# A change to a kernel

A Trainium2 kernel in Tile. Each change is traced through the code before it is run; then its result is given, and at the end why.

## The inputs

The reference program's inputs, by name, type and shape:

~~~text
x: float32 [16, 128, 1024]
ctx_4096: float32 [16, 128, 1024]
g_xattn: float32 [1]
g_ffn: float32 [1]
L0_xattn_Wq: float32 [1024, 1024]
L0_xattn_Wk: float32 [1024, 256]
L0_xattn_Wv: float32 [1024, 256]
L0_xattn_Wo: float32 [1024, 1024]
L0_ffn_W_gate: float32 [2752, 1024]
L0_ffn_W_up: float32 [2752, 1024]
L0_ffn_W_down: float32 [1024, 2752]
~~~

## The kernel

This version passes the check below. Parts that the changes do not touch are left out, as marked.

~~~python
import math
from contextlib import ExitStack
import concourse.bass as bass
import concourse.tile as tile
from concourse import bass_isa, mybir
from concourse._compat import with_exitstack
from concourse.bass import ts
from concourse.masks import make_identity
F32 = mybir.dt.float32
F32R = mybir.dt.float32r
AF = mybir.ActivationFunctionType
ALU = mybir.AluOpType
PSUM = bass.MemoryType.PSUM
DRAM = bass.MemoryType.DRAM
P = 128
NTOK = 2048
D = 1024
KT = D // P
FF = 2752
NFT = 22
KV = 8
G = 4
HD = 32
TB = 512
ONES = 16
VW = 2 * HD + ONES
NBLK = NTOK // TB
BPB = TB // P
EPS = 1e-5
SCALE = 1.0 / math.sqrt(HD)
KQ = KT // 2
NGRP = NTOK // (2 * TB)
CHUNKS = (range(0, 8), range(8, 16), range(16, 22))
BANK = {1: "x", 2: "y", 3: "z", 4: "x", 5: "z", 6: "x", 7: "x"}
ORDER = (1, 5, 6, 2, 7, 3, 4)
FIRST = (1, 2, 5, 6, 7, 3, 4)
QUARTERS = ("m6", "m7", "m3", "m4")
LEAD = 27
RATE = 1.08
@with_exitstack
def flamingo_kernel(ctx: ExitStack, tc: tile.TileContext, x, ctxt, gx, gf, wqkv, wo, wgu, wd, out):
    nc = tc.nc
    def pool(name, side=None, space=None):
        kw = {"name": name, "bufs": 1}
        if side:
            kw["side"] = side
        if space:
            kw["space"] = space
        return tc.tile_pool(**kw)
    cst = ctx.enter_context(pool("cst", "left"))
    dr = ctx.enter_context(pool("dr", None, DRAM))
    mA = ctx.enter_context(pool("mA", "right"))
    fx = ctx.enter_context(pool("fx", "right"))
    ident = cst.tile([P, P], F32, name="ident")
    make_identity(nc, ident)
    mhalf = cst.tile([P, 1], F32, name="mhalf")
    nc.gpsimd.memset(mhalf, -0.5)
    gate = cst.tile([P, 2], F32, name="gate")
    nc.sync.dma_start(gate[:, 0:1], gx.partition_broadcast(P))
    nc.sync.dma_start(gate[:, 1:2], gf.partition_broadcast(P))
    tg = cst.tile([P, 2], F32, name="tg")
    nc.scalar.activation(tg, gate, AF.Tanh)
    qd, kd, vd = ([None] * NBLK for _ in range(3))
    for t in range(NBLK):
        qd[t] = dr.tile([KV // 2, 2, HD, 2 * G, TB], F32, name=f"qd{t}")
        kd[t] = dr.tile([2, HD, KV, TB], F32, name=f"kd{t}")
        vd[t] = dr.tile([TB, KV * VW], F32, name=f"vd{t}")
    od, rd, x1d = ([None] * (NTOK // P) for _ in range(3))
    for b in range(NTOK // P):
        od[b] = dr.tile([VW, G, KV, P], F32, name=f"od{b}")
        rd[b] = dr.tile([G, KV * P], F32, name=f"rd{b}")
        x1d[b] = dr.tile([P, D], F32, name=f"x1d{b}")
    hd = [[dr.tile([BPB, P, len(c), 2 * P], F32, name=f"hd{i}{g}") for g in range(NGRP)] for i, c in enumerate(CHUNKS)]
    yd = [[dr.tile([P, D], F32, name=f"yd{i}{b}") for b in range(NTOK // P)] for i in range(2)]
    def f32(a):
        return a.bitcast(F32)
    def split(h, l, src):
        nc.scalar.copy(h, src)
        nc.vector.tensor_tensor(l, src, f32(h), ALU.subtract)
    def mm3(ps, lh, ll, rh, rl, first, last):
        nc.tensor.matmul(ps, lh, rh, start=first, stop=False)
        nc.tensor.matmul(ps, lh, rl, start=False, stop=False)
        nc.tensor.matmul(ps, ll, rh, start=False, stop=last)
    def layernorm(halves):
        st = cst.tile([P, 2, 6], F32, name="bst", tag="bst", bufs=2)
        for i in range(2):
            nc.vector.bn_stats(st[:, i, :], halves[i])
        mv = cst.tile([P, 2], F32, name="mv", tag="mv", bufs=2)
        nc.vector.bn_aggr(mv, st)
        ve = cst.tile([P, 1], F32, name="ve", tag="ve", bufs=2)
        nc.vector.tensor_scalar(ve, mv[:, 1:2], EPS, None, ALU.add)
        rs = cst.tile([P, 1], F32, name="rs", tag="rs", bufs=2)
        def root():
            nc.gpsimd.tensor_tensor(rs, ve, mhalf, ALU.pow)
        def guess():
            nc.scalar.activation(rs, ve, AF.Ln)
            nc.scalar.activation(rs, rs, AF.Exp, scale=-0.5)
        def refine():
            for _ in range(2):
                z = cst.tile([P, 1], F32, name="nz", tag="nz", bufs=2)
                nc.vector.scalar_tensor_tensor(z, rs, rs, ve, ALU.mult, ALU.mult)
                nc.vector.tensor_scalar(z, z, -0.5, 1.5, ALU.mult, ALU.add)
                nc.vector.tensor_tensor(rs, rs, z, ALU.mult)
        def apply(out, h):
            nc.vector.tensor_scalar(out, h, mv[:, 0:1], rs, ALU.subtract, ALU.mult)
        return root, guess, refine, apply
    def projections(pp, ps_, quarters, hooks):
        seq = [(g, u) for g in range(NGRP) for u in (8, 9, 10, 11, *range(8))]
        ready, at, raws = [], [0], {}
        def room():
            return pp.tile([P, D], F32, name="raw4", tag="raw4", bufs=4)
        def wload(i):
            if i < len(seq):
                raws[i] = room()
                nc.sync.dma_start(raws[i], wqkv[seq[i][1]])
        def wsplit():
            i = at[0]
            if i < len(seq):
                wh = pp.tile([P, D], F32R, name="wh", tag="wh", bufs=2)
                wl = pp.tile([P, D], F32R, name="wl", tag="wl", bufs=2)
                split(wh, wl, raws.pop(i))
                ready.append((wh, wl))
                at[0] += 1
                wload(i + 1)
        ctx_, craws = {}, {}
        def ctx_load(g, i):
            if g < NGRP and i < 2 * KQ:
                a, k = divmod(i, KQ)
                craws[i] = room()
                nc.sync.dma_start(
                    craws[i].rearrange("p (k t) -> p k t", k=2),
                    ctxt[ts(k, 2 * P), ts(2 * g + a, TB)].rearrange("(k p) t -> p k t", p=P),
                )
        def ctx_split(g, i):
            if g < NGRP:
                a, k = divmod(i, KQ)
                if k % 2 == 0:
                    n = QUARTERS[2 * a + k // 2]
                    ctx_[g, a, k // 2] = mA.tile([P, 2, KQ, TB], F32R, name=n, tag=n)
                c = ctx_[g, a, k // 2]
                s = slice(2 * (k % 2), 2 * (k % 2) + 2)
                split(c[:, 0, s], c[:, 1, s], craws.pop(i).rearrange("p (k t) -> p k t", k=2))
        xs, xn, norms = {}, {}, {}
        def xn_room():
            e = [
                fx.tile([P, KQ, TB], F32R, name="raw", tag="raw", bufs=2),
                fx.tile([P, KQ, TB], F32R, name="raw", tag="raw", bufs=2),
                fx.tile([P, KQ, TB], F32R, name="sum", tag="sum"),
                fx.tile([P, KQ, TB], F32R, name="sta", tag="sta"),
            ]
            o = [pp.tile([P, KQ, TB], F32R, name=f"xn{i}", tag=f"xn{i}") for i in range(4)]
            return [[z[0:2], z[2:4]] for z in (e, o)]
        def x_load(g, b):
            if g < NGRP and b < 2 * BPB:
                xs[g, b] = room()
                nc.sync.dma_start(xs[g, b], x[ts(g * 2 * BPB + b, P), :])
        def stats(g, b):
            if g < NGRP and b < 2 * BPB:
                norms[g, b] = layernorm([xs[g, b][:, ts(i, 512)] for i in range(2)])
                norms[g, b][1]()
        def normed(g, b):
            if g < NGRP and b < 2 * BPB:
                _, _, refine, apply = norms.pop((g, b))
                refine()
                apply(xs[g, b], xs[g, b])
        def transposed(g, b):
            x_ = xs.pop((g, b))
            hl = xn[g][b // BPB]
            for h in range(2):
                pt = ps_.tile([P, 4, P], F32, name="mm", tag="mm", bufs=6)
                for i in range(4):
                    nc.tensor.transpose(pt[:, i, :], x_[:, ts(4 * h + i, P)], ident)
                split(hl[0][h][:, :, ts(b % BPB, P)], hl[1][h][:, :, ts(b % BPB, P)], pt)
        def prepare(g, q):
            b, odd = divmod(q, 2)
            if odd:
                normed(g, b + 1)
                transposed(g, b)
                x_load(g, b + 3)
            else:
                stats(g, b + 1)
        def evacuate(ps, dst):
            e = pp.tile([P, 2, TB], F32R, name="e", tag="e", bufs=2)
            split(e[:, 0, :], e[:, 1, :], ps)
            nc.sync.dma_start(dst.rearrange("s d h t -> (d h) s t"), f32(e))
        vts = []
        for i in range(2):
            vts.append(pp.tile([P, KV, VW], F32R, name=f"vt{i}"))
            one = cst.tile([P, 1], F32, name=f"one{i}")
            nc.gpsimd.memset(one, 1.0)
            nc.gpsimd.tensor_copy(vts[i][:, :, HD : HD + ONES], one.unsqueeze(2).to_broadcast([P, KV, ONES]))
        def wo_load(i):
            z, k = i // 2, 2 * (i % 2)
            r = KQ * (z % 2) + k
            craws[i] = room()
            nc.sync.dma_start(
                craws[i].rearrange("p (k t) -> p k t", k=2), wo[r : r + 2, :, ts(z // 2, TB)].rearrange("k p d -> p k d")
            )
        def wo_split(i):
            z, k = i // 2, 2 * (i % 2)
            n = QUARTERS[z]
            if k == 0:
                quarters[n] = mA.tile([P, 2, KQ, TB], F32R, name=n, tag=n)
            m = quarters[n]
            split(m[:, 0, k : k + 2], m[:, 1, k : k + 2], craws.pop(i).rearrange("p (k t) -> p k t", k=2))
# ... lines 206 to 216 left out
        for g in range(NGRP):
            xn[g] = xn_room()
            q = 0
            for f in range(2):
                wh, wl = ready.pop(0)
                for a in range(2):
                    ps = ps_.tile([P, TB], F32, name="mm", tag="mm", bufs=6)
# ... lines 224 to 238 left out
            for a in range(2):
                acc = [ps_.tile([P, TB], F32, name="mm", tag="mm", bufs=6)[:, :256] for _ in range(BPB)]
# ... lines 241 to 271 left out
            for i, (f, a) in enumerate(todo):
# ... lines 273 to 276 left out
                ps = ps_.tile([P, TB], F32, name="mm", tag="mm", bufs=6)
# ... lines 278 to 306 left out
    def attention(ap, ps_, cells, gap, lags, bufs):
        units = [(m, j) for m in range(len(cells)) for j in range(2)]
        ks, vs, qs, pr, mx, ph, pl = ({} for _ in range(7))
        done = {}
        later = {}
        def load_k(m):
            if m < len(cells):
                t, c, b = cells[m]
                bt = ts(b, P)
                ks[m] = ap.tile([96, 2, P], F32R, name="ks", tag="ks", bufs=2)
                h = slice(2 * c, 2 * c + 2)
                nc.sync.dma_start(f32(ks[m][:HD]), kd[t][0, :, h, bt])
                nc.sync.dma_start(f32(ks[m][HD:]), kd[t].rearrange("s d h t -> (s d) h t")[:, h, bt])
        def load_v(m):
            if m < len(cells):
                t, c, b = cells[m]
                vs[m] = ap.tile([P, 2, VW], F32R, name="vta", tag="vta", bufs=2)
                nc.sync.dma_start(
                    f32(vs[m]).rearrange("p h d -> p (h d)"), vd[t][ts(b, P), 2 * c * VW : (2 * c + 2) * VW]
                )
        def load_q(m):
            if m < len(cells):
                t, c, b = cells[m]
                qs[m] = ap.tile([96, 2 * G, P], F32R, name="qs", tag="qs", bufs=2)
                src = qd[t][c, :, :, :, ts(b, P)]
                nc.sync.dma_start(f32(qs[m][: 2 * HD]), src.rearrange("s d h t -> (s d) h t"))
                nc.sync.dma_start(f32(qs[m][2 * HD :]), src[0])
        def scores(n):
            m, j = units[n]
            ps = ps_.tile([P, TB], F32, name="sc", tag="sc")
# ... lines 337 to 342 left out
            pr[n] = ap.tile([P, TB], F32, name="pr", tag="pr", bufs=bufs[0])
            nc.scalar.copy(pr[n], ps)
            mx[n] = ap.tile([P, TB], F32, name="mx", tag="mx")
            nc.gpsimd.partition_all_reduce(mx[n], pr[n], P, bass_isa.ReduceOp.max)
        def shift(n):
            nc.vector.tensor_tensor(pr[n], pr[n], mx.pop(n), ALU.subtract)
        def expo(n):
            nc.scalar.activation(pr[n], pr[n], AF.Exp, scale=SCALE)
            ph[n] = ap.tile([P, TB], F32R, name="ph", tag="ph", bufs=2)
            nc.scalar.copy(ph[n], pr[n])
        def rest(n):
            pl[n] = ap.tile([P, TB], F32R, name="pl", tag="pl", bufs=bufs[1])
            nc.vector.tensor_tensor(pl[n], pr.pop(n), f32(ph[n]), ALU.subtract)
        def gather(n, i):
            m, j = units[n]
            t, c, b = cells[m]
            po = ps_.tile([P, TB], F32, name="av", tag="av")
# ... lines 360 to 364 left out
            os_ = ap.tile([VW, G, P], F32, name="os", tag="os", bufs=2)
# ... lines 366 to 369 left out
            if done[bb] == KV:
                rc = ap.tile([P, 32], F32, name="rc", tag="rc", bufs=2)
                def fetch():
                    nc.sync.dma_start(rc, od[bb][HD].rearrange("g k (r x) -> (g k r) x", x=32))
                def invert():
                    nc.vector.reciprocal(rc, rc)
                    nc.sync.dma_start(rd[bb].rearrange("g (r x) -> (g r) x", x=32), rc)
# ... lines 377 to 385 left out
        steps = tuple(zip((rest, shift, scores, gather, expo), lags))
        last = (n_units - 1) * gap + max(lags)
        i = 0
        while i <= last or later:
# ... lines 390 to 400 left out
            i += 1
    fp = mB = psB = None
    def stile(i):
        n = "abc"[i]
        return (fx if i == 0 else fp).tile([P, 2, 2, KQ, P], F32R, name=f"st{n}", tag=f"st{n}")
    class Outer:
        def __init__(self, g):
            self.g = g
            self.raw, self.rr, self.o, self.xr, self.mv = ({} for _ in range(5))
        def load(self, i):
            if i >= 2 * BPB:
                return
            b = self.g * 2 * BPB + i
            raw = fx.tile([P, 2, KV, P], F32, name="raw", tag="raw", bufs=2)
            nc.sync.dma_start(raw[:, 0], od[b][HD + ONES :].rearrange("d g k t -> (d g) k t"))
            nc.sync.dma_start(raw[:, 1], od[b][:HD].rearrange("d g k t -> (d g) k t"))
            rr = fx.tile([P, 2, KV, P], F32, name="sum", tag="sum")[:, 0]
            for g in range(G):
                nc.sync.dma_start(rr[g::G].rearrange("p h t -> p (h t)"), rd[b][g].partition_broadcast(HD))
            self.raw[i], self.rr[i] = raw, rr
        def rows(self, i):
            if i >= 2 * BPB:
                return
            b = self.g * 2 * BPB + i
            self.xr[i] = []
            for j in range(2):
                c = fp.tile([P, TB], F32, name="c", tag="c", bufs=5)
                nc.sync.dma_start(c, x[ts(b, P), ts(j, TB)])
                self.xr[i].append(c)
        def norm(self, i):
            if i >= 2 * BPB:
                return
            raw, rr = self.raw.pop(i), self.rr.pop(i)
            nc.vector.tensor_tensor(raw[:, 0], raw[:, 0], raw[:, 1], ALU.add)
            nc.vector.tensor_tensor(raw[:, 0], raw[:, 0], rr, ALU.mult)
            o = stile(i % 2)
            split(o[:, 0].rearrange("p h k t -> p (h k) t"), o[:, 1].rearrange("p h k t -> p (h k) t"), raw[:, 0])
            self.o[i] = o
        def product(self, i, cb, j):
            o = self.o[i]
            ps = psB.tile([P, TB], F32, name=f"b{'xz'[j]}", tag=f"b{'xz'[j]}", bufs=2)
            for h in range(2):
                w = cb[QUARTERS[2 * j + h]]
                for k in range(KQ):
                    mm3(ps, o[:, 0, h, k], o[:, 1, h, k], w[:, 0, k], w[:, 1, k], h == k == 0, h == 1 and k == KQ - 1)
            s = self.xr[i][j]
            nc.vector.scalar_tensor_tensor(s, ps, tg[:, 0:1], s, ALU.mult, ALU.add)
            b = self.g * 2 * BPB + i
            nc.sync.dma_start(x1d[b][:, ts(j, TB)], s)
        def second(self, i):
            root, _, _, apply = layernorm(self.xr[i])
            root()
            z = fp.tile([P, 2, 2, TB], F32, name="stc", tag="stc")[:, 0]
            for j in range(2):
                apply(z[:, j], self.xr[i][j])
            self.xr[i] = z
        def transposed(self, i, mq):
            z = self.xr.pop(i)
            for q in range(2):
                pt = psB.tile([P, 4, P], F32, name="by", tag="by", bufs=2)
                for k in range(4):
                    nc.tensor.transpose(pt[:, k, :], z[:, q, ts(k, P)], ident)
                nc.scalar.copy(mq[q, i // BPB][:, :, ts(i % BPB, P)], pt)
    def still(raw, n, eng):
        sb = {}
        a = [[raw[:, i, j] for j in range(2)] for i in range(2)]
        s_ = fx.tile([P, 4, KQ, P], F32, name="sum", tag="sum")
        s1, s2, s3, s4 = (s_[:, i, :n] for i in (1, 0, 2, 3))
        sub, tt = ALU.subtract, eng.tensor_tensor
        def pair(i, names, src):
            k = len(names)
            c = stile(i) if i < 3 else fp.tile([P, 2, 1, KQ, P], F32R, name="std", tag="std")
            split(c[:, 0, :k, :n], c[:, 1, :k, :n], src)
            for i, name in enumerate(names):
                sb[name] = c[:, :, i]
        def first():
            tt(s1, a[1][0], a[1][1], ALU.add)
            tt(s2, s1, a[0][0], sub)
            pair(0, (1, 2), raw[:, 0])
        def second():
            tt(s3, a[0][0], a[1][0], sub)
            tt(s4, a[0][1], s2, sub)
            pair(1, (6, 5), s_[:, 0:2, :n])
        def third():
            pair(2, (7, 3), s_[:, 2:4, :n])
        def fourth():
            pair(3, (4,), raw[:, 1, 1:2])
        return sb, [first, second, third, fourth]
    def product(ps, st, mv, n, start):
        for k in range(n):
            lh, ll, rh, rl = st[:, 0, k], st[:, 1, k], mv[:, 0, k], mv[:, 1, k]
            for i, (l_, r_) in enumerate(((lh, rh), (lh, rl), (ll, rh))):
                nc.tensor.matmul(
                    ps, l_, r_, start=start and k == i == 0, stop=k == n - 1 and i == 2, skip_group_check=not start
                )
    def mtile(name):
        return (mA if name in QUARTERS else mB).tile([P, 2, KQ, TB], F32R, name=name, tag=name)
    class Gated:
        def __init__(self, g, f):
            self.g, self.f, self.n = g, f, KQ
            self.after, self.before = {}, []
        def load(self):
            self.raw = fx.tile([P, 2, 2, KQ, P], F32, name="raw", tag="raw", bufs=2)
            nc.sync.dma_start(self.raw.rearrange("p m h k f -> p m (h k f)"), wgu[self.f].rearrange("m p c -> p m c"))
        def sums(self):
            busy = self.g == 0 and 0 < self.f < NFT - 1
            return still(self.raw, KQ, nc.vector if busy else nc.gpsimd)
        def begin(self):
            self.c = {}
        def room(self, i):
            self.c[i] = fp.tile([P, TB], F32, name="c", tag="c", bufs=5)
            return self.c[i]
        def store(self, src, half):
            c, i = next((c, self.f - r[0]) for c, r in enumerate(CHUNKS) if self.f in r)
            dst = hd[c][self.g][2 * half : 2 * half + 2, :, i].rearrange("b p t -> p b t")
            nc.sync.dma_start(dst, src.rearrange("p (b t) -> p b t", b=2))
        def done(self, p, ps):
            c = self.c
            tt = nc.vector.tensor_tensor
            if p == 1:
                nc.scalar.copy(self.room(1), ps)
            elif p == 2:
                tt(c[1], ps, c[1], ALU.add)
            elif p == 5:
                nc.scalar.copy(self.room(3), ps)
            elif p == 6:
                nc.scalar.copy(self.room(2), ps)
            elif p == 7:
                tt(c[3], ps, c[3], ALU.add)
            elif p == 3:
                tt(c[2], ps, c[2], ALU.add)
                nc.scalar.activation(c[1], c[1], AF.Silu)
                nc.scalar.activation(c[2], c[2], AF.Silu)
                tt(c[2], c[2], c[3], ALU.mult)
                self.store(c[2], 1)
            else:
                tt(c[1], ps, c[1], ALU.mult)
                self.store(c[1], 0)
    class Down:
        PLACE = {1: (0, 0), 2: (0, 0), 5: (1, 1), 6: (0, 1), 7: (1, 1), 3: (0, 1), 4: (1, 0)}
        FIRST, LAST = (1, 5, 6, 4), (2, 7, 3, 4)
        def __init__(self, c, p):
            self.c, self.p, self.n = c, p, len(CHUNKS[c]) // 2
            self.after, self.before = {}, []
            self.y = {}
        def load(self):
            self.raw = fx.tile([P, 2 * self.n, 2 * P], F32, name="raw", tag="raw", bufs=2)
            nc.sync.dma_start(self.raw, hd[self.c][self.p // BPB][self.p % BPB])
        def sums(self):
            return still(self.raw.rearrange("p (h k) (m t) -> p m h k t", h=2, m=2), self.n, nc.gpsimd)
        def fetch(self, p):
            m, j = self.PLACE[p]
            b = 2 * self.p + m
            y = self.y[m, j] = fp.tile([P, TB], F32, name="c", tag="c", bufs=5)
            nc.scalar.dma_start(y, (yd[self.c - 1] if self.c else x1d)[b][:, ts(j, TB)])
        def begin(self):
            pass
        def done(self, p, ps):
            m, j = self.PLACE[p]
            y = self.y[m, j]
            nc.vector.scalar_tensor_tensor(y, ps, tg[:, 1:2], y, ALU.mult, ALU.add)
            if p in self.LAST:
                b = 2 * self.p + m
                last = self.c == len(CHUNKS) - 1
                nc.sync.dma_start(out[ts(b, P), ts(j, TB)] if last else yd[self.c][b][:, ts(j, TB)], y)
    def run(units, cb, ready, steps):
        fetches = [(u, p) for u in units for p in ORDER if isinstance(u, Down) and p in Down.FIRST]
        slot = {(id(u), p): 7 * i + k for i, u in enumerate(units) for k, p in enumerate(ORDER)}
        for i, u in enumerate(units):
            for fn in u.before:
                fn()
            sb, own = ready, steps
            nxt = units[i + 1] if i + 1 < len(units) else None
            ready, steps = nxt.sums() if nxt else (None, [])
            if i + 2 < len(units):
                units[i + 2].load()
            u.begin()
            bank = {}
            for k, p in enumerate(FIRST if i == 0 else ORDER):
                z = BANK[p]
                while fetches and slot[id(fetches[0][0]), fetches[0][1]] <= 7 * i + k + 2:
                    v, q = fetches.pop(0)
                    v.fetch(q)
                fresh = z not in bank
                if fresh:
                    bank[z] = psB.tile([P, TB], F32, name=f"b{z}", tag=f"b{z}", bufs=2)
                product(bank[z], sb[p], cb[f"m{p}"], u.n, fresh)
                u.done(p, bank[z])
                for fn in u.after.get(p, []):
                    fn()
                if own:
                    own.pop(0)()
                elif k >= 3 and steps:
                    steps.pop(0)()
                yield
        run.left = ready, steps
    def casts(cb, n):
        def cast(name, src, k=slice(0, KQ), cols=slice(0, TB)):
            if name not in cb or cb[name] is None:
                cb[name] = mtile(name)
            c = cb[name]
            kk = slice(k.start, min(k.stop, n))
            split(c[:, 0, kk, cols], c[:, 1, kk, cols], src[:, kk, cols])
        return cast
    def swap(cb, units, mq, n, load):
        q = {}
        sub, tt = ALU.subtract, nc.gpsimd.tensor_tensor
        def prefetch():
            for h, j in ((0, 0), (0, 1), (1, 0), (1, 1)):
                q[h, j] = mq.tile([P, KQ, TB], F32, name=f"q{h}{j}", tag=f"q{h}{j}")
                load(q[h, j], h, j)
        def s(h, j):
            return q[h, j][:, :n]
        def make(name, h, j):
            cb[name] = None
            casts(cb, n)(name, q[h, j])
        units[-2].before.append(prefetch)
        u, v = units[-1], units[-1].follow
        u.before.append(lambda: tt(s(0, 1), s(0, 1), s(0, 0), sub))
        u.after[1] = [lambda: make("m1", 0, 0)]
        u.after[5] = [lambda: make("m5", 0, 1), lambda: tt(s(0, 1), s(1, 1), s(0, 1), sub)]
        u.after[2] = [lambda: make("m2", 1, 0)]
        u.after[7] = [lambda: make("m6", 0, 1), lambda: tt(s(0, 0), s(0, 1), s(0, 0), sub)]
        u.after[3] = [lambda: make("m3", 1, 1), lambda: tt(s(1, 0), s(1, 0), s(0, 1), sub)]
        u.after[4] = [lambda: make("m7", 0, 0)]
        v.after[1] = [lambda: make("m4", 1, 0)]
    def outer(g, cb, mq, o, units):
        cast = casts(cb, KQ)
        n = 2 * BPB
        q = {}
        def sums(i):
            o.transposed(i, q)
            if i == BPB - 1:
                cast("m1", q[0, 0])
                cast("m2", q[1, 0])
            if i >= BPB:
                tt = (nc.vector if i >= n - 2 else nc.gpsimd).tensor_tensor
                cols = slice((i % BPB) * P, (i % BPB + 1) * P)
                a, b, c, d = (q[h, j][:, :, cols] for h, j in ((0, 0), (1, 0), (0, 1), (1, 1)))
                tt(c, c, a, ALU.subtract)
                cast("m5", q[0, 1], cols=cols)
                tt(c, d, c, ALU.subtract)
                tt(a, c, a, ALU.subtract)
                tt(b, b, c, ALU.subtract)
        most, rest = slice(0, 3 * P), slice(3 * P, TB)
        four = {"m6": (0, 1), "m7": (0, 0), "m3": (1, 1), "m4": (1, 0)}
        def late(name, cols):
            if cols is most:
                cb[name] = None
            cast(name, q[four[name]], cols=cols)
        for i in range(n):
            if i + 1 < n:
                o.norm(i + 1)
                o.rows(i + 1)
            if i + 2 < n:
                o.load(i + 2)
            else:
                units[i + 2 - n].load()
            o.product(i, cb, 0)
            if i == 0:
                pool_ = mq()
                for h in range(2):
                    for j in range(2):
                        q[h, j] = pool_.tile([P, KQ, TB], F32, name=f"q{h}{j}", tag=f"q{h}{j}")
            else:
                sums(i - 1)
            if i == n - 1:
                ready, steps = units[0].sums()
                steps.pop(0)()
            o.product(i, cb, 1)
            o.second(i)
        late("m6", most)
        late("m7", most)
        units[0].after[1] = [lambda: late("m3", most)]
        units[0].after[2] = [lambda: sums(n - 1)] + [lambda k=k: late(k, rest) for k in ("m6", "m7", "m3")]
        units[0].after[5] = [lambda: late("m4", most), lambda: late("m4", rest)]
        yield from run(units, cb, ready, steps)
    with ExitStack() as body:
        body.enter_context(tc.manual_schedule())
        cb = {}
        o = Outer(0)
        hooks = {
            26: [lambda: o.load(0)],
            29: [lambda: o.norm(0), lambda: o.load(1)],
        }
# ... lines 686 to 702 left out
        fp = body.enter_context(pool("fp", "right"))
        psB = body.enter_context(pool("psB", None, PSUM))
        groups = [[Gated(g, f) for f in range(NFT)] for g in range(NGRP)]
        downs = [[Down(c, p) for p in range(NTOK // (2 * P))] for c in range(len(CHUNKS))]
        tail = groups[1] + sum(downs, [])
        for a, b in zip(tail, tail[1:]):
            a.follow = b
        with pool("mq", "left") as mq:
            o.rows(0)
            host = outer(0, cb, lambda: mq, o, groups[0])
            for _ in range(7):
                next(host)
        o = Outer(1)
        with pool("att", "left") as att, pool("psC", None, PSUM) as psC:
            cells = [(t, c, b) for t in (2, 3) for b in range(BPB) for c in range(KV // 2)]
            follow = attention(att, psC, cells, 2, (3, 1, 0, 5, 2), (3, 2))
            n = 7
            for _ in host:
                n += 1
                next(follow, None)
                if n == 7 * (NFT - 2):
                    break
            for _ in follow:
                pass
        mq = body.enter_context(pool("mq", "left"))
        w = {}
        def quarter(z):
            w[z] = mq.tile([P, KQ, TB], F32, name=f"q{z % 2}{z // 2}", tag=f"q{z % 2}{z // 2}")
            src = wo[KQ * (z % 2) : KQ * (z % 2) + KQ, :, ts(z // 2, TB)]
            nc.sync.dma_start(w[z], src.rearrange("k p d -> p k d"))
        def turn(z):
            cb[QUARTERS[z]] = None
            casts(cb, KQ)(QUARTERS[z], w[z])
# ... lines 736 to 739 left out
        u.after[6] = [lambda: turn(0)]
        u.after[2] = [lambda: (o.norm(0), o.load(1))]
        u.after[7] = [lambda: turn(1)]
        u.after[3] = [lambda: turn(2)]
        u.after[4] = [lambda: turn(3)]
        for _ in host:
            pass
        for name in ("m1", "m2", "m5"):
            cb[name] = None
        def part(c):
            def load(dst, h, j):
                n = len(CHUNKS[c]) // 2
                r = CHUNKS[c][0] * P + h * n * P
                nc.sync.dma_start(dst[:, :n], wd[r : r + n * P, ts(j, TB)].rearrange("(k p) d -> p k d", p=P))
            return load
        swap(cb, groups[1], mq, len(CHUNKS[0]) // 2, part(0))
        for c in range(1, len(CHUNKS)):
            swap(cb, downs[c - 1], mq, len(CHUNKS[c]) // 2, part(c))
        for _ in outer(1, cb, lambda: mq, o, tail):
            pass
def kernel(**inputs):
# ... lines 761 to 764 left out
    w = {k[3:]: np.asarray(v) for k, v in inputs.items() if k.startswith("L0_")}
    def units(a):
        return c(a.reshape(KT, P, -1, P).transpose(2, 1, 0, 3).reshape(-1, P, D))
    def heads(a):
        return c(a.reshape(D, -1, 8, HD).transpose(0, 1, 3, 2).reshape(D, -1))
    def padded(a):
        return np.concatenate([a, np.zeros((NFT * P - FF, D), np.float32)])
# ... lines 772 to 784 left out
    args = [nc.dram_tensor(k, a.shape, mybir.dt.from_np(a.dtype), kind="ExternalInput").ap() for k, a in arrays.items()]
    args.append(nc.dram_tensor("out_x", (NTOK, D), F32, kind="ExternalOutput").ap())
# ... lines 787 to 791 left out
~~~

## The check

Each version is built for the chip and then run in the instruction-level simulator with its race detector on. The run must end, and the outputs must be finite and agree with the reference within bounds. A version can fail by a data race, a semaphore race, a deadlock, NaN or inf, wrong values, a read of memory that it has not written, or a refusal by the build. The simulator fills memory that was never written with NaN and refuses most reads of bytes that still belong to an earlier tile. Tile gives a tile its slot at its first write; tiles of one tag take their slots in the order in which the code first writes them, while other ready work may be reordered; a deadlock over slots is found when the kernel is built. The race detector takes semaphore waits and drains, with what follows from them, as order. Queue order serves between TensorE's matmuls and transposes, except in the row-tile case below; on another engine it does not order a compute instruction's write after an earlier compute instruction's read, whatever the distance. It also counts as data races, when nothing orders them, two engines on one PSUM bank and 32-partition quadrant, reads included; two matmuls from different row tiles of one tiling mode into one bank and quadrant; and two Pool instructions in which different Q7 cores both read or both write the same 16 partitions, the cores being counted from each operand's start partition. A wait on an engine's compute instruction covers its earlier compute instructions. Most reads of SBUF or PSUM bytes last written under another tensor's name are refused, padding included.

## Change 1, to the kernel above

~~~diff
--- before.py
+++ after.py
@@ -33,8 +33,10 @@
 CHUNKS = (range(0, 8), range(8, 16), range(16, 22))
 BANK = {1: "x", 2: "y", 3: "z", 4: "x", 5: "z", 6: "x", 7: "x"}
 ORDER = (1, 5, 6, 2, 7, 3, 4)
-FIRST = (1, 2, 5, 6, 7, 3, 4)
 QUARTERS = ("m6", "m7", "m3", "m4")
+MOST, REST = slice(0, TB - P), slice(TB - P, TB)
+ALL = slice(0, TB)
+FIRST = ((1, ALL), (2, ALL), *((p, c) for c in (MOST, REST) for p in (6, 5, 7)), (3, ALL), (4, ALL))
 LEAD = 27
 RATE = 1.08
 @with_exitstack
@@ -58,8 +60,9 @@
     gate = cst.tile([P, 2], F32, name="gate")
     nc.sync.dma_start(gate[:, 0:1], gx.partition_broadcast(P))
     nc.sync.dma_start(gate[:, 1:2], gf.partition_broadcast(P))
-    tg = cst.tile([P, 2], F32, name="tg")
-    nc.scalar.activation(tg, gate, AF.Tanh)
+    tg = cst.tile([P, 3], F32, name="tg")
+    nc.scalar.activation(tg[:, 0:2], gate, AF.Tanh)
+    nc.vector.tensor_scalar(tg[:, 2:3], tg[:, 1:2], -1.0, None, ALU.mult)
     qd, kd, vd = ([None] * NBLK for _ in range(3))
     for t in range(NBLK):
         qd[t] = dr.tile([KV // 2, 2, HD, 2 * G, TB], F32, name=f"qd{t}")
@@ -71,7 +74,6 @@
         rd[b] = dr.tile([G, KV * P], F32, name=f"rd{b}")
         x1d[b] = dr.tile([P, D], F32, name=f"x1d{b}")
     hd = [[dr.tile([BPB, P, len(c), 2 * P], F32, name=f"hd{i}{g}") for g in range(NGRP)] for i, c in enumerate(CHUNKS)]
-    yd = [[dr.tile([P, D], F32, name=f"yd{i}{b}") for b in range(NTOK // P)] for i in range(2)]
     def f32(a):
         return a.bitcast(F32)
     def split(h, l, src):
@@ -81,10 +83,12 @@
         nc.tensor.matmul(ps, lh, rh, start=first, stop=False)
         nc.tensor.matmul(ps, lh, rl, start=False, stop=False)
         nc.tensor.matmul(ps, ll, rh, start=False, stop=last)
-    def layernorm(halves):
-        st = cst.tile([P, 2, 6], F32, name="bst", tag="bst", bufs=2)
-        for i in range(2):
-            nc.vector.bn_stats(st[:, i, :], halves[i])
+    def moments(st, i, half):
+        if st is None:
+            st = cst.tile([P, 2, 6], F32, name="bst", tag="bst", bufs=2)
+        nc.vector.bn_stats(st[:, i, :], half)
+        return st
+    def layernorm(st):
         mv = cst.tile([P, 2], F32, name="mv", tag="mv", bufs=2)
         nc.vector.bn_aggr(mv, st)
         ve = cst.tile([P, 1], F32, name="ve", tag="ve", bufs=2)
@@ -103,7 +107,11 @@
                 nc.vector.tensor_tensor(rs, rs, z, ALU.mult)
         def apply(out, h):
             nc.vector.tensor_scalar(out, h, mv[:, 0:1], rs, ALU.subtract, ALU.mult)
-        return root, guess, refine, apply
+        def offset():
+            nb = cst.tile([P, 1], F32, name="nb", tag="nb", bufs=2)
+            nc.vector.scalar_tensor_tensor(nb, mv[:, 0:1], -1.0, rs, ALU.mult, ALU.mult)
+            return lambda out, h: nc.scalar.activation(out, h, AF.Identity, bias=nb, scale=rs)
+        return root, guess, refine, apply, offset
     def projections(pp, ps_, quarters, hooks):
         seq = [(g, u) for g in range(NGRP) for u in (8, 9, 10, 11, *range(8))]
         ready, at, raws = [], [0], {}
@@ -156,11 +164,12 @@
                 nc.sync.dma_start(xs[g, b], x[ts(g * 2 * BPB + b, P), :])
         def stats(g, b):
             if g < NGRP and b < 2 * BPB:
-                norms[g, b] = layernorm([xs[g, b][:, ts(i, 512)] for i in range(2)])
+                st = moments(None, 0, xs[g, b][:, :512])
+                norms[g, b] = layernorm(moments(st, 1, xs[g, b][:, 512:]))
                 norms[g, b][1]()
         def normed(g, b):
             if g < NGRP and b < 2 * BPB:
-                _, _, refine, apply = norms.pop((g, b))
+                _, _, refine, apply, _ = norms.pop((g, b))
                 refine()
                 apply(xs[g, b], xs[g, b])
         def transposed(g, b):
@@ -406,14 +415,14 @@
     class Outer:
         def __init__(self, g):
             self.g = g
-            self.raw, self.rr, self.o, self.xr, self.mv = ({} for _ in range(5))
+            self.raw, self.rr, self.o, self.xr, self.st = ({} for _ in range(5))
         def load(self, i):
             if i >= 2 * BPB:
                 return
             b = self.g * 2 * BPB + i
             raw = fx.tile([P, 2, KV, P], F32, name="raw", tag="raw", bufs=2)
             nc.sync.dma_start(raw[:, 0], od[b][HD + ONES :].rearrange("d g k t -> (d g) k t"))
-            nc.sync.dma_start(raw[:, 1], od[b][:HD].rearrange("d g k t -> (d g) k t"))
+            nc.gpsimd.dma_start(raw[:, 0], od[b][:HD].rearrange("d g k t -> (d g) k t"), accum_op=ALU.add)
             rr = fx.tile([P, 2, KV, P], F32, name="sum", tag="sum")[:, 0]
             for g in range(G):
                 nc.sync.dma_start(rr[g::G].rearrange("p h t -> p (h t)"), rd[b][g].partition_broadcast(HD))
@@ -431,15 +440,16 @@
             if i >= 2 * BPB:
                 return
             raw, rr = self.raw.pop(i), self.rr.pop(i)
-            nc.vector.tensor_tensor(raw[:, 0], raw[:, 0], raw[:, 1], ALU.add)
             nc.vector.tensor_tensor(raw[:, 0], raw[:, 0], rr, ALU.mult)
-            o = stile(i % 2)
+            o = stile((i + 1) % 3 if i else 0)
             split(o[:, 0].rearrange("p h k t -> p (h k) t"), o[:, 1].rearrange("p h k t -> p (h k) t"), raw[:, 0])
             self.o[i] = o
-        def product(self, i, cb, j):
+        def product(self, i, cb, j, between=None):
             o = self.o[i]
             ps = psB.tile([P, TB], F32, name=f"b{'xz'[j]}", tag=f"b{'xz'[j]}", bufs=2)
             for h in range(2):
+                if h and between:
+                    between()
                 w = cb[QUARTERS[2 * j + h]]
                 for k in range(KQ):
                     mm3(ps, o[:, 0, h, k], o[:, 1, h, k], w[:, 0, k], w[:, 1, k], h == k == 0, h == 1 and k == KQ - 1)
@@ -447,10 +457,14 @@
             nc.vector.scalar_tensor_tensor(s, ps, tg[:, 0:1], s, ALU.mult, ALU.add)
             b = self.g * 2 * BPB + i
             nc.sync.dma_start(x1d[b][:, ts(j, TB)], s)
-        def second(self, i):
-            root, _, _, apply = layernorm(self.xr[i])
+            self.st[i] = moments(self.st.get(i), j, s)
+        def second(self, i, meanwhile):
+            root, *_, offset = layernorm(self.st.pop(i))
             root()
-            z = fp.tile([P, 2, 2, TB], F32, name="stc", tag="stc")[:, 0]
+            if meanwhile:
+                meanwhile()
+            z = fp.tile([P, 2, TB], F32, name="std", tag="std")
+            apply = offset()
             for j in range(2):
                 apply(z[:, j], self.xr[i][j])
             self.xr[i] = z
@@ -474,21 +488,21 @@
             for i, name in enumerate(names):
                 sb[name] = c[:, :, i]
         def first():
-            tt(s1, a[1][0], a[1][1], ALU.add)
+            tt(s1, a[1][0], a[1][1], sub)
             tt(s2, s1, a[0][0], sub)
             pair(0, (1, 2), raw[:, 0])
         def second():
             tt(s3, a[0][0], a[1][0], sub)
-            tt(s4, a[0][1], s2, sub)
+            tt(s4, a[0][1], s2, ALU.add)
             pair(1, (6, 5), s_[:, 0:2, :n])
         def third():
             pair(2, (7, 3), s_[:, 2:4, :n])
         def fourth():
             pair(3, (4,), raw[:, 1, 1:2])
         return sb, [first, second, third, fourth]
-    def product(ps, st, mv, n, start):
+    def product(ps, st, mv, n, start, cols):
         for k in range(n):
-            lh, ll, rh, rl = st[:, 0, k], st[:, 1, k], mv[:, 0, k], mv[:, 1, k]
+            lh, ll, rh, rl = st[:, 0, k], st[:, 1, k], mv[:, 0, k, cols], mv[:, 1, k, cols]
             for i, (l_, r_) in enumerate(((lh, rh), (lh, rl), (ll, rh))):
                 nc.tensor.matmul(
                     ps, l_, r_, start=start and k == i == 0, stop=k == n - 1 and i == 2, skip_group_check=not start
@@ -503,7 +517,7 @@
             self.raw = fx.tile([P, 2, 2, KQ, P], F32, name="raw", tag="raw", bufs=2)
             nc.sync.dma_start(self.raw.rearrange("p m h k f -> p m (h k f)"), wgu[self.f].rearrange("m p c -> p m c"))
         def sums(self):
-            busy = self.g == 0 and 0 < self.f < NFT - 1
+            busy = self.g == 0 or self.f < 2
             return still(self.raw, KQ, nc.vector if busy else nc.gpsimd)
         def begin(self):
             self.c = {}
@@ -514,21 +528,20 @@
             c, i = next((c, self.f - r[0]) for c, r in enumerate(CHUNKS) if self.f in r)
             dst = hd[c][self.g][2 * half : 2 * half + 2, :, i].rearrange("b p t -> p b t")
             nc.sync.dma_start(dst, src.rearrange("p (b t) -> p b t", b=2))
-        def done(self, p, ps):
+        def done(self, p, ps, cols):
             c = self.c
             tt = nc.vector.tensor_tensor
-            if p == 1:
-                nc.scalar.copy(self.room(1), ps)
+            if p in (1, 5, 6):
+                i = {1: 1, 5: 3, 6: 2}[p]
+                if cols in (ALL, MOST):
+                    self.room(i)
+                nc.scalar.copy(c[i][:, cols], ps)
             elif p == 2:
                 tt(c[1], ps, c[1], ALU.add)
-            elif p == 5:
-                nc.scalar.copy(self.room(3), ps)
-            elif p == 6:
-                nc.scalar.copy(self.room(2), ps)
             elif p == 7:
-                tt(c[3], ps, c[3], ALU.add)
+                tt(c[3][:, cols], c[3][:, cols], ps, ALU.subtract)
             elif p == 3:
-                tt(c[2], ps, c[2], ALU.add)
+                tt(c[2], ps, c[2], ALU.subtract)
                 nc.scalar.activation(c[1], c[1], AF.Silu)
                 nc.scalar.activation(c[2], c[2], AF.Silu)
                 tt(c[2], c[2], c[3], ALU.mult)
@@ -539,32 +552,51 @@
     class Down:
         PLACE = {1: (0, 0), 2: (0, 0), 5: (1, 1), 6: (0, 1), 7: (1, 1), 3: (0, 1), 4: (1, 0)}
         FIRST, LAST = (1, 5, 6, 4), (2, 7, 3, 4)
+        MINUS = (6, 7)
         def __init__(self, c, p):
             self.c, self.p, self.n = c, p, len(CHUNKS[c]) // 2
             self.after, self.before = {}, []
             self.y = {}
+            self.last = c == len(CHUNKS) - 1
+            self.late = not self.last or p < 2
         def load(self):
             self.raw = fx.tile([P, 2 * self.n, 2 * P], F32, name="raw", tag="raw", bufs=2)
             nc.sync.dma_start(self.raw, hd[self.c][self.p // BPB][self.p % BPB])
         def sums(self):
-            return still(self.raw.rearrange("p (h k) (m t) -> p m h k t", h=2, m=2), self.n, nc.gpsimd)
+            near = self.p < 2
+            return still(
+                self.raw.rearrange("p (h k) (m t) -> p m h k t", h=2, m=2), self.n, nc.vector if near else nc.gpsimd
+            )
+        def row(self, p):
+            m, j = self.PLACE[p]
+            return 2 * self.p + m, ts(j, TB)
+        def room(self, p):
+            self.y[self.PLACE[p]] = y = fp.tile([P, TB], F32, name="c", tag="c", bufs=5)
+            return y
         def fetch(self, p):
-            m, j = self.PLACE[p]
-            b = 2 * self.p + m
-            y = self.y[m, j] = fp.tile([P, TB], F32, name="c", tag="c", bufs=5)
-            nc.scalar.dma_start(y, (yd[self.c - 1] if self.c else x1d)[b][:, ts(j, TB)])
+            b, cols = self.row(p)
+            nc.scalar.dma_start(self.room(p), x1d[b][:, cols])
         def begin(self):
             pass
-        def done(self, p, ps):
-            m, j = self.PLACE[p]
-            y = self.y[m, j]
-            nc.vector.scalar_tensor_tensor(y, ps, tg[:, 1:2], y, ALU.mult, ALU.add)
+        def done(self, p, ps, _):
+            g = tg[:, 2:3] if p in self.MINUS else tg[:, 1:2]
+            if self.late and p in self.FIRST:
+                y = self.room(p)
+                nc.scalar.activation(y, ps, AF.Copy, scale=g)
+            else:
+                y = self.y[self.PLACE[p]]
+                nc.vector.scalar_tensor_tensor(y, ps, g, y, ALU.mult, ALU.add)
             if p in self.LAST:
-                b = 2 * self.p + m
-                last = self.c == len(CHUNKS) - 1
-                nc.sync.dma_start(out[ts(b, P), ts(j, TB)] if last else yd[self.c][b][:, ts(j, TB)], y)
+                b, cols = self.row(p)
+                old = x1d[b][:, cols]
+                if not self.last:
+                    nc.gpsimd.dma_start(old, y, accum_op=ALU.add)
+                else:
+                    if self.late:
+                        nc.gpsimd.dma_start(y, old, accum_op=ALU.add)
+                    nc.sync.dma_start(out[ts(b, P), cols], y)
     def run(units, cb, ready, steps):
-        fetches = [(u, p) for u in units for p in ORDER if isinstance(u, Down) and p in Down.FIRST]
+        fetches = [(u, p) for u in units for p in ORDER if isinstance(u, Down) and not u.late and p in Down.FIRST]
         slot = {(id(u), p): 7 * i + k for i, u in enumerate(units) for k, p in enumerate(ORDER)}
         for i, u in enumerate(units):
             for fn in u.before:
@@ -576,7 +608,7 @@
                 units[i + 2].load()
             u.begin()
             bank = {}
-            for k, p in enumerate(FIRST if i == 0 else ORDER):
+            for k, (p, cols) in enumerate(FIRST if i == 0 else [(p, ALL) for p in ORDER]):
                 z = BANK[p]
                 while fetches and slot[id(fetches[0][0]), fetches[0][1]] <= 7 * i + k + 2:
                     v, q = fetches.pop(0)
@@ -584,13 +616,13 @@
                 fresh = z not in bank
                 if fresh:
                     bank[z] = psB.tile([P, TB], F32, name=f"b{z}", tag=f"b{z}", bufs=2)
-                product(bank[z], sb[p], cb[f"m{p}"], u.n, fresh)
-                u.done(p, bank[z])
-                for fn in u.after.get(p, []):
+                product(bank[z][:, cols], sb[p], cb[f"m{p}"], u.n, fresh, cols)
+                u.done(p, bank[z][:, cols], cols)
+                for fn in u.after.get(k if i == 0 else p, []):
                     fn()
                 if own:
                     own.pop(0)()
-                elif k >= 3 and steps:
+                elif k in ((4, 7, 8, 9) if i == 0 else (3, 4, 5, 6)) and steps:
                     steps.pop(0)()
                 yield
         run.left = ready, steps
@@ -602,28 +634,42 @@
             kk = slice(k.start, min(k.stop, n))
             split(c[:, 0, kk, cols], c[:, 1, kk, cols], src[:, kk, cols])
         return cast
-    def swap(cb, units, mq, n, load):
+    def swap(cb, units, mq, n, src):
         q = {}
-        sub, tt = ALU.subtract, nc.gpsimd.tensor_tensor
+        def load(i, h, j):
+            h_, j_ = divmod(i, 2)
+            q[i] = mq.tile([P, KQ, TB], F32, name=f"q{h_}{j_}", tag=f"q{h_}{j_}")
+            nc.sync.dma_start(q[i][:, :n], src(h, j))
+        def add(i, h, j):
+            nc.gpsimd.dma_start(q[i][:, :n], src(h, j), accum_op=ALU.add)
         def prefetch():
-            for h, j in ((0, 0), (0, 1), (1, 0), (1, 1)):
-                q[h, j] = mq.tile([P, KQ, TB], F32, name=f"q{h}{j}", tag=f"q{h}{j}")
-                load(q[h, j], h, j)
-        def s(h, j):
-            return q[h, j][:, :n]
-        def make(name, h, j):
+            load(0, 0, 0)
+            load(1, 0, 0)
+            load(2, 1, 0)
+            load(3, 1, 1)
+            add(1, 0, 1)
+        def make(name, i):
             cb[name] = None
-            casts(cb, n)(name, q[h, j])
+            casts(cb, n)(name, q[i])
+        def first():
+            make("m1", 0)
+            load(0, 0, 1)
+            add(0, 1, 1)
+        def fifth():
+            make("m5", 1)
+            add(1, 1, 1)
+        def sixth():
+            make("m6", 1)
+            add(1, 1, 0)
         units[-2].before.append(prefetch)
         u, v = units[-1], units[-1].follow
-        u.before.append(lambda: tt(s(0, 1), s(0, 1), s(0, 0), sub))
-        u.after[1] = [lambda: make("m1", 0, 0)]
-        u.after[5] = [lambda: make("m5", 0, 1), lambda: tt(s(0, 1), s(1, 1), s(0, 1), sub)]
-        u.after[2] = [lambda: make("m2", 1, 0)]
-        u.after[7] = [lambda: make("m6", 0, 1), lambda: tt(s(0, 0), s(0, 1), s(0, 0), sub)]
-        u.after[3] = [lambda: make("m3", 1, 1), lambda: tt(s(1, 0), s(1, 0), s(0, 1), sub)]
-        u.after[4] = [lambda: make("m7", 0, 0)]
-        v.after[1] = [lambda: make("m4", 1, 0)]
+        u.after[1] = [first]
+        u.after[5] = [fifth]
+        u.after[2] = [lambda: make("m2", 2)]
+        u.after[3] = [lambda: make("m3", 3)]
+        u.after[4] = [sixth]
+        v.after[1] = [lambda: make("m7", 0)]
+        v.after[6] = [lambda: make("m4", 1)]
     def outer(g, cb, mq, o, units):
         cast = casts(cb, KQ)
         n = 2 * BPB
@@ -634,20 +680,25 @@
                 cast("m1", q[0, 0])
                 cast("m2", q[1, 0])
             if i >= BPB:
-                tt = (nc.vector if i >= n - 2 else nc.gpsimd).tensor_tensor
+                add = nc.vector.tensor_tensor
                 cols = slice((i % BPB) * P, (i % BPB + 1) * P)
                 a, b, c, d = (q[h, j][:, :, cols] for h, j in ((0, 0), (1, 0), (0, 1), (1, 1)))
-                tt(c, c, a, ALU.subtract)
-                cast("m5", q[0, 1], cols=cols)
-                tt(c, d, c, ALU.subtract)
-                tt(a, c, a, ALU.subtract)
-                tt(b, b, c, ALU.subtract)
-        most, rest = slice(0, 3 * P), slice(3 * P, TB)
-        four = {"m6": (0, 1), "m7": (0, 0), "m3": (1, 1), "m4": (1, 0)}
+                add(a, a, c, ALU.add)
+                cast("m5", q[0, 0], cols=cols)
+                add(c, c, d, ALU.add)
+                add(a, a, d, ALU.add)
+                add(b, b, a, ALU.add)
+        four = {"m6": (0, 0), "m7": (0, 1), "m3": (1, 1), "m4": (1, 0)}
         def late(name, cols):
-            if cols is most:
+            if cols is MOST:
                 cb[name] = None
             cast(name, q[four[name]], cols=cols)
+        def between(i):
+            if i:
+                sums(i - 1)
+            if i == n - 1:
+                late("m6", MOST)
+                late("m7", MOST)
         for i in range(n):
             if i + 1 < n:
                 o.norm(i + 1)
@@ -656,24 +707,21 @@
                 o.load(i + 2)
             else:
                 units[i + 2 - n].load()
+            if i == n - 1:
+                steps.pop(0)()
             o.product(i, cb, 0)
             if i == 0:
                 pool_ = mq()
                 for h in range(2):
                     for j in range(2):
                         q[h, j] = pool_.tile([P, KQ, TB], F32, name=f"q{h}{j}", tag=f"q{h}{j}")
-            else:
-                sums(i - 1)
-            if i == n - 1:
+            o.product(i, cb, 1, lambda: between(i))
+            o.second(i, (lambda: late("m3", MOST)) if i == n - 1 else None)
+            if i == n - 2:
                 ready, steps = units[0].sums()
                 steps.pop(0)()
-            o.product(i, cb, 1)
-            o.second(i)
-        late("m6", most)
-        late("m7", most)
-        units[0].after[1] = [lambda: late("m3", most)]
-        units[0].after[2] = [lambda: sums(n - 1)] + [lambda k=k: late(k, rest) for k in ("m6", "m7", "m3")]
-        units[0].after[5] = [lambda: late("m4", most), lambda: late("m4", rest)]
+        units[0].after[0] = [lambda: late("m4", MOST)]
+        units[0].after[1] = [lambda: sums(n - 1)] + [lambda k=k: late(k, REST) for k in four]
         yield from run(units, cb, ready, steps)
     with ExitStack() as body:
         body.enter_context(tc.manual_schedule())
@@ -710,17 +758,20 @@
         with pool("mq", "left") as mq:
             o.rows(0)
             host = outer(0, cb, lambda: mq, o, groups[0])
-            for _ in range(7):
+            for _ in range(5):
                 next(host)
         o = Outer(1)
         with pool("att", "left") as att, pool("psC", None, PSUM) as psC:
             cells = [(t, c, b) for t in (2, 3) for b in range(BPB) for c in range(KV // 2)]
             follow = attention(att, psC, cells, 2, (3, 1, 0, 5, 2), (3, 2))
-            n = 7
+            n = 8
+            next(follow)
+            for _ in range(3):
+                next(host)
             for _ in host:
+                next(follow, None)
                 n += 1
-                next(follow, None)
-                if n == 7 * (NFT - 2):
+                if n == len(FIRST) + 7 * (NFT - 3):
                     break
             for _ in follow:
                 pass
@@ -747,11 +798,11 @@
         for name in ("m1", "m2", "m5"):
             cb[name] = None
         def part(c):
-            def load(dst, h, j):
+            def src(h, j):
                 n = len(CHUNKS[c]) // 2
                 r = CHUNKS[c][0] * P + h * n * P
-                nc.sync.dma_start(dst[:, :n], wd[r : r + n * P, ts(j, TB)].rearrange("(k p) d -> p k d", p=P))
-            return load
+                return wd[r : r + n * P, ts(j, TB)].rearrange("(k p) d -> p k d", p=P)
+            return src
         swap(cb, groups[1], mq, len(CHUNKS[0]) // 2, part(0))
         for c in range(1, len(CHUNKS)):
             swap(cb, downs[c - 1], mq, len(CHUNKS[c]) // 2, part(c))
~~~

### Trace

1. Hunks in diff order.
- `FIRST` becomes ten (product, columns) pairs; `MOST` is 0:384, `REST` is 384:512.
- `tg` gets a third column; `yd` goes.
- `layernorm` splits into `moments` and `layernorm`, with a new `offset` (tag `nb`, two slots).
- `Outer.load` adds the second `od` half by an accumulating Pool DMA. `norm` rotates over sta/stb/stc. `product` takes `between`, and `second` puts `z` on tag `std`.
- `still` changes signs; `product` takes `cols`; `Gated.done` and `Down.done` change signs. `Down` accumulates into `x1d`.
- `run` gets new hook keys and step positions. `swap` forms its sums by DMA. `outer` is reordered, and the host/attention counts change.

2. Stationary algebra. Now s1=a10-a11, s2=s1-a00, s3=a00-a10, s4=a01+s2. `pair(1, (6, 5), s_[:, 0:2...])` maps slot 0 (s2) to 6 and slot 1 (s1) to 5. Moving side in `sums`: m5=b00+b01, m6=b00+b01+b11, m7=b01+b11, m4=b10+b00+b01+b11, m3=b11. Relative to the old scheme this negates A's second column, B's second row and B's first column. Then C00=P1+P2, C10=P1+P6+P7+P4, C01=P5+P3-P1-P6, C11=P5-(P1+P6+P7).

3. Does `Gated.done` give these? Bank x holds P1, then +P6, +P7, +P4; z holds P5, then +P3. c1=P1+P2. c2=P1+P6, then `tt(c[2], ps, c[2], ALU.subtract)` is P5+P3-c2, which is C01. c3=P5, then `tt(c[3][:, cols], c[3][:, cols], ps, ALU.subtract)` is P5-(P1+P6+P7), which is C11. p=4 multiplies C10 by c1. All four agree.

4. `Down.done`: `MINUS = (6, 7)`. y01=-g(P1+P6)+g(P5+P3); y11=gP5-g(P1+P6+P7); y10=+g(P1+P6+P7+P4); y00=gP1+gP2. `tg[:, 2:3]` is written once as -tg1 before use. These match step 2.

5. Split columns in the first unit. Order: 1, 2, 6M, 5M, 7M, 6R, 5R, 7R, 3, 4. Does 5R accumulate onto stale data? 5M is fresh on z, so its first matmul has start=True. The Trainium skill's PSUM page states that this clears the bits of the whole 2 KiB bank, not only the written columns. 5R's first matmul therefore finds clear bits and overwrites, and later ones add. x was started over all columns by P1. 7M alters only x[0:384], whose c2 part was copied after 6M, so 6R reads P1+P6 intact. `room(i)` runs at ALL or MOST only, so REST lands in the same tile.

6. Moving tiles for that unit. `between(7)` runs `sums(6)` (columns 256:384 of the second half), then m6 and m7 MOST. Are the old m6/m7 still needed? They are the j=0 operands, finished by `o.product(7, cb, 0)`; the remaining h=1 half uses m4. m3 MOST comes in `second` after the product, and m4 MOST at k=0. At k=1 come `sums(7)` and the REST casts of all four, m5's REST within `sums`. 6M starts at k=2. m1 and m2 are cast at `sums(3)`, before i=4 modifies q00. No column is read before being cast.

7. Steps. `units[0].sums()` and `first` run at i=6, `second` at the start of i=7, `third` at k=0, `fourth` at k=1. sb[6] and sb[5] are needed at k=2,3; sb[7] at k=4; sb[4] at k=9. The next unit pops at 4,7,8,9, which is four; later units at 3..6, also four. units[0]'s raw is loaded earlier in i=6, after `o.norm(7)` was issued, so that slot and the single `sum` slot (rr7) have their last reads behind them.

8. Stationary slots. o0 sta, o1 stc, o2 sta, o3 stb, o4 stc, o5 sta, o6 stb, o7 stc. o2's write at i=1 follows product(0). Unit 0's pair 0 takes sta after o5's products; pair 1 takes stb after o6; pair 2 takes stc at k=0 after o7. Is `std` a cycle? z(i-1) is transposed in `between(i)`, before `second(i)` writes z(i). z(7) is transposed by the k=1 hook, and `fourth` pops after the hooks. Both `std` shapes are 1024 fp32 per partition. No slot cycle.

9. `between` inside an open bz group: the transposes write a `by` bank, a different bank, so bz's bits stay. z(i-1) was produced by earlier instructions, so TensorE does not wait on later work.

10. Normalisation: nb=-mean*rs, then Identity(rs*h+nb), equal to (h-mean)*rs. nb and rs are [P,1] pointers, legal for ACTIVATE. `bst` has at most one live tile in `Outer`. Both halves of `st` are written, at j=0 and j=1, before `bn_aggr`. `Copy` with a [P,1] fp32 scale from PSUM into SBUF is an ordinary ACTIVATE form.

11. Accumulating DMAs. All are issued from GpSimd, and dtypes match. The DMA page warns that an accumulate beside another access of the same bytes loses data unless the earlier semaphore is awaited. Each pair here touches a tracked tile (`raw[:, 0]`, `q[i]`, `y`, `x1d[b]`), so Tile inserts the waits. raw[:, 1] is no longer written in `Outer`; is it read? `norm` uses only raw[:, 0]. od rows 48:80 and 0:32 both give 128 partitions.

12. `x1d` chain: written by `Outer.product`, += at c=0, += at c=1, read at c=2. For p<2 the final form is y += old, then the out DMA from y. For p≥2, `fetch` gets x1d; the c=1 accumulate for those rows was issued six or more units earlier. Tile orders it as RAW.

13. Slots of `c` at the late/non-late seam (c=2, p=1 to 2): y00, y11, y01, fetch(1), fetch(5), then room(4) as the sixth. It waits on y00, whose out DMA was issued at k=3. No deadlock.

14. `swap`: q0=b00, q1=b00+b01, q2=b10, q3=b11. After u's 1: m1, then q0 becomes b01+b11. After 5: m5, then q1+=b11. After 4: m6 from q1, then q1+=b10. v casts m7 after its 1 (used k=4) and m4 after its 6 (used k=6). u's last uses of m6, m7, m4 precede all these. With n=3 only `[:, :n]` is written and cast. v is never unit 0 of `run`, so keys stay product numbers.

15. Counts: 5 host steps end after k=4, and the last q read is at k=1, so closing `mq` is safe. 5+3=8=n; the break at 10+7*19=143 is the end of unit 19, as before.

16. Space in bytes: m tiles 7*16384=114688; fx 32768; fp 8192+8192+4096+10240=30720; mq 32768; together 210944. cst is 512 for ident plus small tiles in 32-byte units, about 608 including the new 64 of `nb`: near 212064, under about 212,800.

17. Omitted lines in attention and around `u` are unseen; nothing printed shows them using `yd` or the old hook keys. The riskiest new access is 5R into z without start, closed by `start=start and k == i == 0` on 5M clearing the whole bank. The next is the `x1d` accumulate chain, closed by tracking of the `dr` tiles. No fault was found, so the forecast is a pass.

Verdict before the run: it passes the check (chance of passing: 82 in 100).

### Result

The version passed the check.

## Why change 1 passed

A near version deadlocked:

~~~text
DeadlockException: Deadlock detected!
Tile stc_5019 (needed by I-5020, InstTensorCopy from kernel.py::80) is waiting for a slot of tag 'stc' (without tag= or offset=, a tile's tag is its name) of pool 'fp' (bufs=1); all of that tag's slots are held by stc_4885.
If the tiles on a line above must be live at the same time, raise bufs= for their tag or give some of them another tag.
  line 838, in kernel: with tile.TileContext(nc, schedule_with_timeline_sim=True) as tc:
~~~

From that version to this one:

~~~diff
--- before.py
+++ after.py
@@ -623,5 +623,5 @@
                 if own:
                     own.pop(0)()
-                elif k >= 3 and steps:
+                elif k in ((4, 7, 8, 9) if i == 0 else (3, 4, 5, 6)) and steps:
                     steps.pop(0)()
                 yield
~~~

The tightest place is the ten-product first unit. Unit 0 reads stc (`pair(2, (7, 3), ...)`) at k=4, 7 and 8. The next unit's `third` writes a new stc tile, and tag `stc` has one slot.

The near version popped steps at every k from 3. `first` ran at k=3, `second` at k=4 and `third` at k=5, before 7R and product 3. The new stc split therefore waits for product 3. Under `tc.manual_schedule()`, the k=6 `nc.scalar.copy(c[i][:, cols], ps)` of 5R sits behind it on ScalarE's FIFO queue. Product 3 writes bank z, which that copy reads, so it waits too, and the cycle closes. The message names the tag, the one slot and a copy at `kernel.py::80`, likely the `nc.scalar.copy` in `split`; the z-bank link is derived from the code. The stb tile, early at k=4, only waits: 6R and 5R need no later copy.

`k in ((4, 7, 8, 9) if i == 0 else ...)` pops `second` after 5R (k=6), `third` after product 3 (k=8) and `fourth` after product 4 (k=9). The rule is slot release after the last reader, from the code and message; the skill pages give the FIFO queue.

On a chip. No chip run of this version is shown, and a pass in the simulator leaves that open.

The trace in hindsight. The forecast was right. Step 7 came nearest: it counted "4,7,8,9, which is four" pops but did not compare them with unit 0's last reads of stb (k=6), stc (k=8) and std (k=9). Step 8 tested slots only up to unit 0's own pairs, so the next unit's tiles were never closed, and step 17 named 5R's accumulation as the riskiest access instead. The pass settles, for this check, the doubts over 5R, the `x1d` accumulates, the `c` seam and the 212064-byte total. Step 17 left the unseen attention lines open.

To carry over. When a loop body gains iterations and prepares the next unit's tiles in one-slot tags, compare each preparing step's position with the last read of the tile it replaces, and check what sits behind it on its in-order queue.
